# A change to a kernel

A Trainium2 kernel in Tile for eight cores. Each change is traced through the code before it is run; then its result is given, and at the end why.

## The inputs

From the reference program:

~~~python
kernel_name = 'mk_conv_seq_d2_conv_nchw512_r4_6c5825'
~~~

The reference program's inputs, by name, type and shape, before any split over the cores:

~~~text
x: bfloat16 [32, 128, 32, 32]
L0_conv_gn_w: bfloat16 [128]
L0_conv_gn_b: bfloat16 [128]
L0_conv_qkv_w: bfloat16 [384, 128]
L0_conv_qkv_b: bfloat16 [384]
L0_conv_proj_w: bfloat16 [128, 128]
L0_conv_proj_b: bfloat16 [128]
L1_conv_Wq: bfloat16 [16, 128]
L1_conv_bq: bfloat16 [16]
L1_conv_Wk: bfloat16 [16, 128]
L1_conv_bk: bfloat16 [16]
L1_conv_Wv: bfloat16 [128, 128]
L1_conv_bv: bfloat16 [128]
L1_conv_gamma: bfloat16 [1]
~~~

## The kernel

This version passes the check below. Lines that stand in the diff are not repeated here, as marked.

~~~python
from concourse import mybir
import concourse.bass as bass
from concourse.masks import make_identity
from concourse.libnrt import PhysicalAddress
from concourse.replica_groups import get_dma_mask_from_physical, logical_to_physical_core_id
BF = mybir.dt.bfloat16
F32 = mybir.dt.float32
FR = mybir.dt.float32r
ACTF = mybir.ActivationFunctionType
OP = mybir.AluOpType
AX = mybir.AxisListType
NB = 4
N = 1024
# ... lines 14 to 24 stand in the diff
    out = outs[0][:, :, :, :]
    x_in = ins["x"].rearrange("b c h w -> c b (h w)")
    out_all = out.rearrange("b c h w -> c b (h w)")
    out_v = out.rearrange("(r b) c h w -> b c r (h w)", r=8)
    from contextlib import ExitStack
    with ExitStack() as es:
        cst = es.enter_context(tc.sbuf_pool(name="cst", bufs=1))
# ... lines 32 to 40 stand in the diff
            xs.append(t)
        for arm in tc.SwitchCoreId([mybir.EngineType.SP], n=128):
            r0 = arm.logical % 8 * NB
            for b in range(NB):
                nc.sync.dma_start(out=xs[b][:], in_=x_in[:, r0 + b, :])
        w3 = cst.tile([C, 3, C], BF, name="w3")
        nc.scalar.dma_start(out=w3[:], in_=ins["L0_conv_qkv_w"].rearrange("(t p) c -> p t c", p=C))
        pw = cst.tile([C, C], BF, name="pw")
        nc.sync.dma_start(out=pw[:], in_=ins["L0_conv_proj_w"])
        vecs = cst.tile([C, 8], BF, name="vecs")
        nc.scalar.dma_start(out=vecs[:, 0:1], in_=col(ins["L0_conv_gn_w"]))
        nc.scalar.dma_start(out=vecs[:, 1:2], in_=col(ins["L0_conv_gn_b"]))
        nc.scalar.dma_start(out=vecs[:, 2:5], in_=ins["L0_conv_qkv_b"].rearrange("(t p) -> p t", p=C))
        nc.gpsimd.dma_start(out=vecs[:, 5:6], in_=col(ins["L0_conv_proj_b"]))
        nc.gpsimd.dma_start(out=vecs[:, 6:7], in_=col(ins["L1_conv_bv"]))
        nc.gpsimd.dma_start(out=vecs[:, 7:8], in_=ins["L1_conv_gamma"].unsqueeze(1).to_broadcast([C, 1]))
        wqk = cst.tile([16, 2, C], BF, name="wqk")
        nc.sync.dma_start(out=wqk[:, 0, :], in_=ins["L1_conv_Wq"])
        nc.sync.dma_start(out=wqk[:, 1, :], in_=ins["L1_conv_Wk"])
        wv1 = cst.tile([C, C], BF, name="wv1")
        nc.sync.dma_start(out=wv1[:], in_=ins["L1_conv_Wv"])
        bqk = cst.tile([C, 2], BF, name="bqk")
        nc.gpsimd.memset(bqk[:], 0.0)
# ... lines 64 to 116 stand in the diff
        a0 = cst.tile([C, C], BF, name="a0")
        nc.vector.tensor_scalar(a0[:], p0[:, 0:128], SCALE, None, OP.mult)
        u0 = cst.tile([C, 1], F32, name="u0")
        nc.vector.tensor_scalar(u0[:], p0[:, 128:129], SCALE, None, OP.mult)
        pT = sml.tile([C, 512], BF, name="sm")
        nc.tensor.transpose(pT[:, 0:128], pw[:], ident[:])
        nc.tensor.transpose(pT[:, 128:256], wv1[:], ident[:])
        nc.tensor.transpose(pT[:, 256:272], wqk[:, 0, :], ident[0:16, 0:16])
        nc.tensor.transpose(pT[:, 272:288], wqk[:, 1, :], ident[0:16, 0:16])
        pwT = cst.tile([C, C], BF, name="pwT")
        nc.vector.tensor_copy(pwT[:], pT[:, 0:128])
        wv1T = cst.tile([C, C], FR, name="wv1T")
        nc.vector.tensor_scalar(wv1T[:], pT[:, 128:256], vf[:, 7:8], None, OP.mult)
        wq4 = cst.tile([C, 4, 32], FR, name="wq4")
        wk4 = cst.tile([C, 4, 32], FR, name="wk4")
        zer = cst.tile([C, C], F32, name="zer")
        nc.gpsimd.memset(zer[:], 0.0)
        for w4, o in ((wq4, 256), (wk4, 272)):
            nc.vector.tensor_copy(w4[:].rearrange("p a b -> p (a b)"), zer[:])
            nc.vector.tensor_copy(w4[:, :, 1:17], pT[:, o:o + 16].unsqueeze(1).to_broadcast([C, 4, 16]))
        p1 = sml.tile([C, 512], F32, name="sm")
        nc.tensor.matmul(p1[:, 0:128], w3[:, 2, :], pwT[:], start=True, stop=True)
        nc.tensor.matmul(p1[:, 128:129], pwT[:], vecs[:, 4:5], start=True, stop=True)
        w2 = cst.tile([C, C], BF, name="w2")
        nc.vector.tensor_copy(w2[:], p1[:, 0:128])
        pbv = cst.tile([C, 1], F32, name="pbv")
        nc.vector.tensor_add(pbv[:], p1[:, 128:129], vf[:, 5:6])
        gbv = cst.tile([C, 1], F32, name="gbv")
        nc.vector.tensor_mul(gbv[:], vf[:, 6:7], vf[:, 7:8])
# ... lines 146 to 258 stand in the diff
        def send(cc, k):
            for arm in tc.SwitchCoreId([mybir.EngineType.Pool, mybir.EngineType.SP], n=128):
                rank = arm.logical % 8
                chip = arm.logical - rank
                home = logical_to_physical_core_id(chip)
                if rank == 0:
                    if k == 0:
                        cc.wait_entry_barrier(synchronizes=[r[:] for r in recv] + [fl[:]])
                    total = sum(bin(mask_of(logical_to_physical_core_id(chip + r), home)).count("1")
                                for r in range(1, 8))
                    if k == "flags":
                        continue
                    for kk in ([k - 1] if k else []) + ([k, "flags"] if k == 2 * NB - 1 else []):
                        if kk == "flags":
                            cc.wait_inc(cc.sems[2 * NB], total, acquire=[fl[:]])
                            continue
                        b, hh = divmod(kk, 2)
                        sl = slice(hh * HN, (hh + 1) * HN)
                        nc.sync.dma_start(out=out_v[b][:, 0, sl], in_=fins[b][:, sl])
                        cc.wait_inc(cc.sems[kk], total, acquire=[recv[b][:, :, sl]])
                        nc.sync.dma_start(out=out_v[b][:, 1:8, sl], in_=recv[b][:, :, sl])
                else:
                    pa = PhysicalAddress.from_phys(home)
                    kw = dict(pid=pa.pnc, routing_id=pa.rid, dma_engine_mask=mask_of(arm.pa.phys, home))
                    if k == "flags":
                        cc.remote_dma(fl[0:1, rank:rank + 1], okc[0:1, 1:2], remote_sem=cc.sems[2 * NB], **kw)
                        continue
# ... lines 286 to 414 stand in the diff
                    sl = slice(hh * HN, (hh + 1) * HN)
                    nc.tensor.matmul(p[:], w, src[:, sl], start=True, stop=True)
                    nc.scalar.activation(dst[:, sl], p[:], ACTF.Identity, bias=bias)
            def attend(qf, kk, src, w, resid, bias, dst):
                v = sp.tile([C, 8, C], BF, name="sv")
                for m in range(8):
                    p = spm.tile([C, HN], F32, name="spm")
                    nc.tensor.matmul(p[:, 0:C], src[:, m * C:(m + 1) * C], w, start=True, stop=True)
                    nc.vector.tensor_copy(v[:, m, :], p[:, 0:C])
                for j in range(8):
                    s = sps.tile([C, 2, HN], F32, name="ss")
                    for i in range(2):
                        nc.tensor.matmul(s[:, i, :], qf[:, j * C:(j + 1) * C], kk[:, i * HN:(i + 1) * HN],
                                         start=True, stop=True)
                    nm = sp.tile([C, 3], F32, name="snm")
                    nc.vector.tensor_reduce(nm[:, 0:1], s[:], AX.XY, OP.max, negate=True)
                    p = sp.tile([C, 8, C], BF, name="spr")
                    nc.scalar.activation(p[:].rearrange("p a b -> p (a b)"), s[:].rearrange("p a b -> p (a b)"),
                                         ACTF.Exp, bias=nm[:, 0:1])
                    nc.vector.tensor_reduce(nm[:, 1:2], p[:], AX.XY, OP.add)
                    nc.vector.reciprocal(nm[:, 2:3], nm[:, 1:2])
                    pt = spm.tile([C, 8, C], BF, name="spm")
                    for m in range(8):
                        nc.tensor.transpose(pt[:, m, :], p[:, m, :], ident[:])
                    ptt = sp.tile([C, 8, C], BF, name="spt")
                    nc.vector.tensor_copy(ptt[:], pt[:])
                    o = spm.tile([C, HN], F32, name="spm")
                    for m in range(8):
                        nc.tensor.matmul(o[:, 0:C], ptt[:, m, :], v[:, m, :], start=m == 0, stop=m == 7)
                    on = sp.tile([C, C], BF, name="son")
                    nc.vector.tensor_scalar(on[:], o[:, 0:C], nm[:, 2:3], None, OP.mult)
                    tr = spm.tile([C, 8, C], BF, name="spm")
                    nc.tensor.transpose(tr[:, 0, :], on[:], ident[:])
                    sl = slice(j * C, (j + 1) * C)
                    nc.vector.scalar_tensor_tensor(dst[:, sl], resid[:, sl], bias, tr[:, 0, :], OP.add, OP.add)
            t = sp.tile([C, N], BF, name="st")
            project(a0[:], h, t, u0[:])
            x1 = sp.tile([C, N], FR, name="sx1")
            attend(t, h, h, w2[:], x, pbv[:], x1)
            q = sp.tile([C, N], FR, name="sq4")
            k = sp.tile([C, N], FR, name="sk4")
            project(wq4f, x1, q, bqkf[:, 0:1])
            project(wk4f, x1, k, bqkf[:, 1:2])
            y = sp.tile([C, N], BF, name="sy")
            attend(q[0:32, :], k[0:32, :], x1, wv1T[:], x1[:].bitcast(F32), gbv[:], y)
            nc.sync.dma_start(out=out_all[:, bass.ds(ib, 1), :].rearrange("c b n -> c (b n)"), in_=y[:])
        inner.close()
        fs = cst.tile([1, 2], F32, name="fs")
        nc.vector.tensor_add(fl[0:1, 0:1], fl[0:1, 0:1], okc[0:1, 1:2])
        nc.vector.tensor_reduce(fs[:, 0:1], fl[:], AX.X, OP.add)
        fi = cst.tile([1, 1], mybir.dt.int32, name="fi")
        nc.vector.tensor_scalar(fi[:], fs[:, 0:1], float(9 * NB * N), None, OP.not_equal)
        flag = nc.values_load(fi[0:1, 0:1], min_val=0, max_val=1)
        with tc.If(flag != 0):
            with tc.sbuf_pool(name="sp", bufs=1) as sp, tc.psum_pool(name="sps", bufs=2) as sps, \
                    tc.psum_pool(name="spm", bufs=2) as spm:
                with tc.For_i(0, 8 * NB, 1) as ib:
                    safe_batch(ib, sp, sps, spm)
~~~

## The check

Each version is built for the chip and then run in the instruction-level simulator with its race detector on. The run must end, and the outputs must be finite and agree with the reference within bounds. A version can fail by a data race, a semaphore race, a deadlock, NaN or inf, wrong values, a read of memory that it has not written, or a refusal by the build. The simulator fills memory that was never written with NaN and refuses most reads of bytes that still belong to an earlier tile. Tile gives a tile its slot at its first write; tiles of one tag take their slots in the order in which the code first writes them, while other ready work may be reordered; a deadlock over slots is found when the kernel is built. The race detector takes semaphore waits and drains, with what follows from them, as order. Queue order serves between TensorE's matmuls and transposes, except in the row-tile case below; on another engine it does not order a compute instruction's write after an earlier compute instruction's read, whatever the distance. It also counts as data races, when nothing orders them, two engines on one PSUM bank and 32-partition quadrant, reads included; two matmuls from different row tiles of one tiling mode into one bank and quadrant; and two Pool instructions in which different Q7 cores both read or both write the same 16 partitions, the cores being counted from each operand's start partition. A wait on an engine's compute instruction covers its earlier compute instructions. Most reads of SBUF or PSUM bytes last written under another tensor's name are refused, padding included.

## Change 1, to the kernel above

~~~diff
--- before.py
+++ after.py
@@ -14,11 +14,97 @@
 C = 128
 HN = 512
 SAFE_LO, SAFE_HI = 1e-30, 1e30
+BANKS = {"ex": 3, "sm": 3}
+PRI = (0, 3, 1, 40, 6, 8)
 SCALE = float(C) ** -0.5
 def input_shard_spec():
     return {}
 def col(ap):
     return ap.unsqueeze(1)
+class Schedule:
+    LAT = 0.2
+    def __init__(self, slots):
+        self.ops = []
+        self.slots = slots
+    def op(self, eng, deps, emit, prio, alloc=None, release=(), lat=None, k32=0):
+        o = dict(eng=eng, deps=[d for d in deps if d is not None], emit=emit, prio=prio, alloc=alloc,
+                 release=list(release), lat=lat, k32=k32, end=None, start=None)
+        self.ops.append(o)
+        return o
+    def run(self):
+        engines = sorted({e for o in self.ops for e in o["eng"]})
+        free = {e: 0.0 for e in engines}
+        queue = {p: [0.0] * k for p, k in self.slots.items()}
+        head = {p: 0 for p in self.slots}
+        waiting = list(self.ops)
+        order = []
+        now = 0.0
+        lanes = 0.0
+        burst = 0
+        was32 = False
+        while waiting:
+            best = None
+            nxt = float("inf")
+            for o in waiting:
+                if any(d["end"] is None for d in o["deps"]):
+                    continue
+                t0 = max([0.0] + [d["end"] + (self.LAT if d["lat"] is None else d["lat"]) for d in o["deps"]])
+                if o["alloc"]:
+                    q = queue[o["alloc"]][head[o["alloc"]] % self.slots[o["alloc"]]]
+                    if q is None:
+                        continue
+                    t0 = max(t0, q)
+                for e in o["eng"]:
+                    t = max(t0, free[e])
+                    if t <= now:
+                        p = o["prio"]
+                        if e == "PE" and was32 and o["k32"] and burst + o["k32"] <= 4:
+                            p -= 1000
+                        if best is None or p < best[0]:
+                            best = (p, o, e)
+                    else:
+                        nxt = min(nxt, t)
+            if best is None:
+                assert nxt < float("inf"), "no work can start"
+                now = nxt
+                continue
+            _, o, e = best
+            dur = o["eng"][e]
+            o["start"] = now
+            end = now + dur
+            if e == "PE":
+                if o["k32"]:
+                    if was32 and burst + o["k32"] <= 4:
+                        burst += o["k32"]
+                        end = max(lanes, now + dur)
+                        free[e] = now + 0.03
+                    else:
+                        begin = max(now + (0 if was32 else 0.1), lanes if was32 else 0)
+                        end = begin + dur
+                        burst = o["k32"]
+                        free[e] = begin + 0.03
+                    lanes = end
+                    was32 = True
+                else:
+                    if was32:
+                        end = max(lanes, now) + 0.1 + dur
+                    was32 = False
+                    free[e] = end
+            else:
+                free[e] = end
+            o["end"] = end
+            if o["alloc"]:
+                p = o["alloc"]
+                o["slot"] = head[p] % self.slots[p]
+                queue[p][o["slot"]] = None
+                head[p] += 1
+            for r in o["release"]:
+                r["left"] = r.get("left", r.get("users", 1)) - 1
+                if r["left"] == 0:
+                    queue[r["alloc"]][r["slot"]] = end + self.LAT
+            waiting.remove(o)
+            order.append((o, e))
+        return order
 def kernel(tc, ins, outs):
     nc = tc.nc
     ins = {k: v[tuple(slice(None) for _ in v.shape)] for k, v in ins.items()}
@@ -32,9 +118,9 @@
         inner = es.enter_context(ExitStack())
         wk = inner.enter_context(tc.sbuf_pool(name="wk", bufs=2))
         pp = inner.enter_context(tc.sbuf_pool(name="pp", bufs=2))
-        big = inner.enter_context(tc.psum_pool(name="big", bufs=3))
+        big = inner.enter_context(tc.psum_pool(name="big", bufs=BANKS["ex"]))
         mxp = inner.enter_context(tc.psum_pool(name="mxp", bufs=1))
-        sml = inner.enter_context(tc.psum_pool(name="sml", bufs=3))
+        sml = inner.enter_context(tc.psum_pool(name="sml", bufs=BANKS["sm"]))
         xs = []
         for b in range(NB):
             t = cst.tile([C, N], BF, name=f"x{b}")
@@ -64,53 +150,62 @@
         for i, nm in enumerate(("L1_conv_bq", "L1_conv_bk")):
             for j in range(4):
                 nc.gpsimd.dma_start(out=bqk[32 * j + 1:32 * j + 17, i:i + 1], in_=col(ins[nm]))
+        identf = cst.tile([C, C], F32, name="identf")
+        make_identity(nc, identf[:])
         ident = cst.tile([C, C], BF, name="ident")
-        make_identity(nc, ident[:])
+        nc.vector.tensor_copy(ident[:], identf[:])
         g4 = cst.tile([C, 32, 4], F32, name="g4")
         nc.gpsimd.memset(g4[:], 0.25)
         nc.gpsimd.affine_select(out=g4[:], in_=g4[:], compare_op=OP.is_ge, fill=0.0, base=0,
                                 pattern=[[-4, 32], [0, 4]], channel_multiplier=1)
         nc.gpsimd.affine_select(out=g4[:], in_=g4[:], compare_op=OP.is_ge, fill=0.0, base=3,
                                 pattern=[[4, 32], [0, 4]], channel_multiplier=-1)
-        sel = cst.tile([C, 4, 32], BF, name="sel")
-        nc.gpsimd.memset(sel[:], 0.0)
-        nc.gpsimd.memset(sel[:, :, 0:1], 1.0)
         vf = cst.tile([C, 8], F32, name="vf")
         nc.vector.tensor_copy(vf[:], vecs[:])
         bqkf = cst.tile([C, 2], F32, name="bqkf")
         nc.vector.tensor_copy(bqkf[:], bqk[:])
         for j in range(4):
             nc.vector.memset(bqkf[32 * j:32 * j + 1, 1:2], 1.0)
-        mhalf = cst.tile([C, 1], F32, name="mhalf")
+        mhalf = cst.tile([C, NB], F32, name="mhalf")
         nc.gpsimd.memset(mhalf[:], -0.5)
-        hs = [None] * NB
-        def affine(x, pool, psum):
-            st = pool.tile([C, 2, 6], F32, name="st")
-            for i in range(2):
-                nc.vector.bn_stats(st[:, i, :], x[:, i * HN:(i + 1) * HN])
-            ms = pool.tile([C, 2], F32, name="ms")
-            nc.vector.bn_aggr(ms[:], st[:])
-            nc.vector.scalar_tensor_tensor(ms[:, 1:2], ms[:, 0:1], ms[:, 0:1], ms[:, 1:2], OP.mult, OP.add)
-            gp = psum.tile([C, 512], F32, name="spm" if psum.name == "spm" else "sm")
-            nc.tensor.matmul(gp[:, 0:2], g4[:].rearrange("p a b -> p (a b)"), ms[:], start=True, stop=True)
-            gm = pool.tile([C, 2], F32, name="gm")
-            nc.vector.tensor_copy(gm[:], gp[:, 0:2])
-            ve = pool.tile([C, 4], F32, name="ve")
-            nc.vector.tensor_mul(ve[:, 0:1], gm[:, 0:1], gm[:, 0:1])
-            nc.vector.scalar_tensor_tensor(ve[:, 1:2], gm[:, 1:2], 1e-5, ve[:, 0:1], OP.add, OP.subtract)
-            nc.gpsimd.tensor_tensor(ve[:, 2:3], ve[:, 1:2], mhalf[:], OP.pow)
-            ab = pool.tile([C, 3], F32, name="ab")
-            nc.vector.tensor_mul(ab[:, 0:1], ve[:, 2:3], vf[:, 0:1])
-            nc.vector.tensor_mul(ab[:, 1:2], gm[:, 0:1], ab[:, 0:1])
-            nc.vector.scalar_tensor_tensor(ab[:, 2:3], ab[:, 1:2], -1.0, vf[:, 1:2], OP.mult, OP.add)
-            return ab[:, 0:1], ab[:, 2:3]
-        def gnorm(lo, hi):
-            for b in range(lo, hi):
-                aa, bb = affine(xs[b], wk, sml)
-                h = cst.tile([C, N], BF, name=f"h{b}")
-                (nc.vector if b == 0 else nc.gpsimd).tensor_scalar(h[:], xs[b][:], aa, bb, OP.mult, OP.add)
-                hs[b] = h
-        gnorm(0, 1)
+        def affine(tiles, pool, psum, pname):
+            k = len(tiles)
+            ms, sq, gm, ve, rs, aa, bb = (pool.tile([C, NB, 2] if n in ("ms", "gm") else [C, NB], F32, name=n, bufs=1)
+                                          for n in ("ms", "sq", "gm", "ve", "rs", "aa", "bb"))
+            gp = []
+            def stats(i):
+                st = pool.tile([C, 2, 6], F32, name="st")
+                for hh in range(2):
+                    nc.vector.bn_stats(st[:, hh, :], tiles[i][:, hh * HN:(hh + 1) * HN])
+                nc.vector.bn_aggr(ms[:, i, :], st[:])
+            def square():
+                nc.vector.tensor_mul(sq[:, :k], ms[:, :k, 0], ms[:, :k, 0])
+                nc.vector.tensor_add(ms[:, :k, 1], ms[:, :k, 1], sq[:, :k])
+            def group():
+                gp.append(psum.tile([C, 512], F32, name=pname))
+                nc.tensor.matmul(gp[0][:, 0:2 * k], g4[:].rearrange("p a b -> p (a b)"),
+                                 ms[:, :k, :].rearrange("p a b -> p (a b)"), start=True, stop=True)
+            def variance():
+                nc.vector.tensor_copy(gm[:, :k, :], gp[0][:, 0:2 * k].rearrange("p (a b) -> p a b", b=2))
+                nc.vector.tensor_mul(sq[:, :k], gm[:, :k, 0], gm[:, :k, 0])
+                nc.vector.scalar_tensor_tensor(ve[:, :k], gm[:, :k, 1], 1e-5, sq[:, :k], OP.add, OP.subtract)
+            def root():
+                nc.gpsimd.tensor_tensor(rs[:, :k], ve[:, :k], mhalf[:, :k], OP.pow)
+            def coefs():
+                nc.vector.tensor_scalar(aa[:, :k], rs[:, :k], vf[:, 0:1], None, OP.mult)
+                nc.vector.tensor_mul(bb[:, :k], gm[:, :k, 0], aa[:, :k])
+                nc.vector.tensor_scalar(bb[:, :k], bb[:, :k], -1.0, vf[:, 1:2], OP.mult, OP.add)
+            return stats, square, group, variance, root, coefs, aa, bb
+        def affine_now(tiles, pool, psum, pname):
+            stats, square, group, variance, root, coefs, aa, bb = affine(tiles, pool, psum, pname)
+            for i in range(len(tiles)):
+                stats(i)
+            for f in (square, group, variance, root, coefs):
+                f()
+            return aa, bb
+        hs = [cst.tile([C, N], BF, name=f"h{b}") for b in range(NB)]
+        aa, bb = affine_now(xs[0:1], wk, sml, "sm")
+        nc.vector.tensor_scalar(hs[0][:], xs[0][:], aa[:, 0:1], bb[:, 0:1], OP.mult, OP.add)
         p0 = sml.tile([C, 512], F32, name="sm")
         nc.tensor.matmul(p0[:, 0:128], w3[:, 0, :], w3[:, 1, :], start=True, stop=True)
         nc.tensor.matmul(p0[:, 128:129], w3[:, 1, :], vecs[:, 2:3], start=True, stop=True)
@@ -146,113 +241,25 @@
         vts = [cst.tile([C, 8, C + 1], BF, name=f"vt{i}") for i in range(8)]
         for t in vts:
             nc.gpsimd.memset(t[:, :, C:C + 1], 1.0)
-        x1s = [None] * NB
+        x1s = [wk.tile([C, N], FR, name="x1", bufs=NB) for b in range(NB)]
         fins = xs
         rls = cst.tile([C, 2, NB, 8], F32, name="rls")
         wq4f = wq4[:].rearrange("p a b -> p (a b)")
         wk4f = wk4[:].rearrange("p a b -> p (a b)")
-        self_ = sel[:].rearrange("p a b -> p (a b)")
-        def values(lhs, rhs, vt, g, eng):
-            pv = sml.tile([C, 4, C], F32, name="sm")
-            for i in range(4):
-                m = g * 4 + i
-                nc.tensor.matmul(pv[:, i, :], lhs[:, m * C:(m + 1) * C], rhs[:], start=True, stop=True)
-            if eng is nc.scalar:
-                nc.scalar.copy(vt[:, g * 4:(g + 1) * 4, 0:C], pv[:])
-            else:
-                eng.tensor_copy(vt[:, g * 4:(g + 1) * 4, 0:C], pv[:])
-        class Attend:
-            def __init__(self, tag, b, lhsf, rhsf, vt, resid, bias, dst, rl):
-                self.tag, self.b, self.lhsf, self.rhsf, self.vt = tag, b, lhsf, rhsf, vt
-                self.resid, self.bias, self.dst, self.rl = resid, bias, dst, rl
-                self.ps = {}
-                self.o = {}
-            def scores(self, k):
-                hh, p = divmod(k, 4)
-                pt = pp.tile([C, 2, HN], BF, name=f"P{self.tag}{p}")
-                sps = []
-                for i in range(2):
-                    m = 2 * p + i
-                    sp = big.tile([C, HN], F32, name="bg")
-                    nc.tensor.matmul(sp[:], self.lhsf(m), self.rhsf(m, hh), start=True, stop=True)
-                    sps.append(sp)
-                for i in range(2):
-                    nc.scalar.activation(pt[:, i, :], sps[i][:], ACTF.Exp)
-                self.ps[hh, p] = pt
-            def av(self, q, part):
-                hh, j2 = divmod(q, 2)
-                if part == 0:
-                    self.avt = sml.tile([C, 2, C + 1], F32, name="sm")
-                j = 2 * j2 + part
-                for m in range(8):
-                    nc.tensor.matmul(self.avt[:, part, :], self.ps[hh, m // 2][:, m % 2, j * C:(j + 1) * C],
-                                     self.vt[:, m, :], start=m == 0, stop=m == 7)
-                if part == 1:
-                    if j2 == 0:
-                        self.o[hh] = wk.tile([C, 4, C], BF, name=f"o{self.tag}")
-                    rl = self.rl[:, 2 * q:2 * q + 2]
-                    nc.vector.reciprocal(rl, self.avt[:, :, C])
-                    nc.vector.tensor_tensor(self.o[hh][:, 2 * j2:2 * j2 + 2, :], self.avt[:, :, 0:C],
-                                            rl.unsqueeze(2).to_broadcast([C, 2, C]), OP.mult)
-            def back(self, hh):
-                tr = sml.tile([C, 4, C], BF, name="sm")
-                for j in range(4):
-                    nc.tensor.transpose(tr[:, j, :], self.o[hh][:, j, :], ident[:])
-                sl = slice(hh * HN, (hh + 1) * HN)
-                nc.vector.scalar_tensor_tensor(self.dst[:, sl], self.resid[:, sl], self.bias[:],
-                                               tr[:].rearrange("p a b -> p (a b)"), OP.add, OP.add)
-        class Max:
-            def __init__(self, b):
-                self.b, self.x1, self.vt = b, x1s[b], vts[4 + b]
-                self.q4 = wk.tile([C, N], FR, name="q4", bufs=2)
-                self.k4 = wk.tile([C, N], FR, name="k4", bufs=3)
-                self.nm = wk.tile([C, 8], F32, name="nm")
-                self.q4b = wk.tile([C, N], FR, name="q4b", bufs=3)
-                self.dg = wk.tile([C, 8, C], BF, name="dg")
-            def qk(self, hh):
-                sl = slice(hh * HN, (hh + 1) * HN)
-                for w4, dst, i in ((wk4f, self.k4, 1), (wq4f, self.q4, 0)):
-                    pq = sml.tile([C, HN], F32, name="sm")
-                    nc.tensor.matmul(pq[:], w4, self.x1[:, sl], start=True, stop=True)
-                    nc.scalar.activation(dst[:, sl], pq[:], ACTF.Identity, bias=bqkf[:, i:i + 1])
-            def smax(self, j):
-                sp = mxp.tile([C, 2, HN], F32, name="mx")
-                for i in range(2):
-                    g = 32 * (2 * (j % 2) + i)
-                    nc.tensor.matmul(sp[:, i, :], self.q4[g:g + 32, j * C:(j + 1) * C],
-                                     self.k4[g:g + 32, i * HN:(i + 1) * HN], start=True, stop=True)
-                nc.vector.tensor_reduce(self.nm[:, j:j + 1], sp[:], AX.XY, OP.max, negate=True)
-                nc.gpsimd.tensor_scalar(self.dg[:, j, :], ident[:], self.nm[:, j:j + 1], None, OP.mult)
-            def sel(self, hh):
-                pr = sml.tile([C, HN], F32, name="sm")
-                nc.tensor.matmul(pr[:], self_, self.dg[:, hh * 4:hh * 4 + 4, :].rearrange("p a b -> p (a b)"),
-                                 start=True, stop=True)
-                sl = slice(hh * HN, (hh + 1) * HN)
-                nc.vector.tensor_tensor(self.q4b[:, sl], self.q4[:, sl].bitcast(F32), pr[:], OP.add)
-            def lf(self, m):
-                g = 32 * (m % 4)
-                return self.k4[g:g + 32, m * C:(m + 1) * C]
-            def rf(self, m, hh):
-                g = 32 * (m % 4)
-                return self.q4b[g:g + 32, hh * HN:(hh + 1) * HN]
-        def make_t(b, hh, t):
-            pt = sml.tile([C, HN], F32, name="sm")
-            nc.tensor.matmul(pt[:], a0[:], hs[b][:, hh * HN:(hh + 1) * HN], start=True, stop=True)
-            nc.scalar.activation(t[:, hh * HN:(hh + 1) * HN], pt[:], ACTF.Identity, bias=u0[:])
         fl = cst.tile([1, 8], F32, name="fl")
         nc.vector.memset(fl[:], float(NB * N))
         okc = cst.tile([C, 2], F32, name="okc")
         ok = cst.tile([C, 2, NB * 8], F32, name="ok")
         onec = cst.tile([C, 1], F32, name="onec")
         nc.vector.memset(onec[:], 1.0)
-        def count_safe():
+        def safe_rows():
             r0 = rls[:, 0, :, :].rearrange("p a b -> p (a b)")
             nc.vector.tensor_scalar(ok[:, 0, :], r0, SAFE_LO, None, OP.is_ge)
             nc.vector.scalar_tensor_tensor(ok[:, 1, :], r0, SAFE_HI, ok[:, 0, :], OP.is_le, OP.mult)
             nc.vector.tensor_reduce(okc[:, 0:1], ok[:, 1, :], AX.X, OP.add)
-            cp = sml.tile([C, 512], F32, name="sm")
-            nc.tensor.matmul(cp[0:1, 0:1], okc[:, 0:1], onec[:], start=True, stop=True)
-            nc.vector.tensor_copy(okc[0:1, 1:2], cp[0:1, 0:1])
+        def count_safe(box):
+            box.append(sml.tile([C, 512], F32, name="sm"))
+            nc.tensor.matmul(box[0][0:1, 0:1], okc[:, 0:1], onec[:], start=True, stop=True)
         recv = [cst.tile([C, 7, N], BF, name=f"recv{b}") for b in range(NB)]
         def mask_of(src, dst):
             return get_dma_mask_from_physical(src, dst)
@@ -286,129 +293,180 @@
                     b, hh = divmod(k, 2)
                     sl = slice(hh * HN, (hh + 1) * HN)
                     cc.remote_dma(recv[b][:, rank - 1, sl], fins[b][:, sl], remote_sem=cc.sems[k], **kw)
-        done = {}
-        step = [0]
-        def ready(u, lag=1):
-            return u in done and done[u] + lag <= step[0]
-        att0, att1, mx = {}, {}, {}
-        def prep(b):
-            t = wk.tile([C, N], BF, name="t")
-            x1s[b] = wk.tile([C, N], FR, name="x1", bufs=4)
-            h = hs[b]
-            att0[b] = Attend("a", b, lambda m: h[:, m * C:(m + 1) * C], lambda m, hh: t[:, hh * HN:(hh + 1) * HN],
-                             vts[b], xs[b], pbv, x1s[b], rls[:, 0, b, :])
-            return t
-        ts = {0: prep(0)}
         cc = inner.enter_context(tc.collective(replica_groups=[list(range(8))],
                                                shared_outs=[r[:] for r in recv] + [fl[:]], sems=2 * NB + 1))
+        sch = Schedule({"ex": BANKS["ex"], "mx": 1, "sm": BANKS["sm"], "Pa": 16, "Pb": 16})
+        engine = {"ACT": nc.scalar, "DVE": nc.vector}
+        lane = [0]
+        def row(k):
+            lane[0] = (lane[0] + 1) % 4
+            return slice(32 * lane[0], 32 * lane[0] + 32)
+        def add(e, dst, src, bias):
+            if e == "ACT":
+                nc.scalar.activation(dst, src, ACTF.Identity, bias=bias)
+            else:
+                nc.vector.tensor_scalar(dst, src, bias, None, OP.add)
+        def copy(e, dst, src):
+            if e == "ACT":
+                nc.scalar.copy(dst, src)
+            else:
+                nc.vector.tensor_copy(dst, src)
+        def half(hh):
+            return slice(hh * HN, (hh + 1) * HN)
+        def through(pname, pe_dur, pe_deps, pe_emit, ev, ev_emit, prio, tile=(HN, F32), ev_deps=(), lat=None):
+            box = []
+            def first(e):
+                shape, dt = tile
+                box.append(sml.tile([C] + (list(shape) if isinstance(shape, tuple) else [shape]), dt, name="sm"))
+                pe_emit(box[0])
+            a = sch.op({"PE": pe_dur}, pe_deps, first, prio, alloc="sm")
+            z = sch.op(ev, [a] + list(ev_deps), lambda e: ev_emit(e, box[0]), prio, release=[a], lat=lat)
+            return z
+        ADD = {"ACT": 0.571, "DVE": 0.663}
+        CPY = {"ACT": 0.478, "DVE": 0.598}
+        def mm_proj(w, src, hh):
+            return lambda ps: nc.tensor.matmul(ps[:], w, src[:, half(hh)], start=True, stop=True)
+        def values(src, w, vt, g, deps, prio):
+            def pe(ps):
+                for i in range(4):
+                    m = g * 4 + i
+                    nc.tensor.matmul(ps[:, i, :], src[:, m * C:(m + 1) * C], w[:], start=True, stop=True)
+            return through("sm", 0.28, deps, pe, CPY, lambda e, ps: copy(e, vt[:, g * 4:g * 4 + 4, 0:C], ps[:]), prio,
+                           tile=((4, C), F32))
+        def attend(tag, b, score, score_deps, k32, vt, vdeps, resid, bias, dst, rl, prio):
+            res, norms = [], []
+            for hh in range(2):
+                pts, exps = {}, []
+                for m in range(8):
+                    box = []
+                    def pe_h(e, m=m, box=box, hh=hh):
+                        box.append(big.tile([C, HN], F32, name="bg"))
+                        score(box[0], m, hh)
+                    def act(e, m=m, box=box, pts=pts):
+                        pts[m] = pp.tile([C, HN], BF, name=f"P{tag}", bufs=16)
+                        nc.scalar.activation(pts[m][:], box[0][:], ACTF.Exp)
+                    a = sch.op({"PE": 0.27}, score_deps(m, hh), pe_h, prio + 10 * hh + m * 0.1, alloc="ex", k32=k32)
+                    x = sch.op({"ACT": 0.478}, [a], act, prio + 10 * hh + m * 0.1, alloc="P" + tag, release=[a])
+                    exps.append(x)
+                ob = []
+                nrm = []
+                for x in exps:
+                    x["users"] = 4
+                for j2 in range(2):
+                    box = []
+                    parts = []
+                    for part in range(2):
+                        def pe(e, part=part, j2=j2, box=box, pts=pts):
+                            if part == 0:
+                                box.append(sml.tile([C, 2, C + 1], F32, name="sm"))
+                            j = 2 * j2 + part
+                            for m in range(8):
+                                nc.tensor.matmul(box[0][:, part, :], pts[m][:, j * C:(j + 1) * C], vt[:, m, :],
+                                                 start=m == 0, stop=m == 7)
+                        parts.append(sch.op({"PE": 0.53}, exps + vdeps + parts, pe, prio + 10 * hh + 5 + j2 * 0.2 - part * 3,
+                                            alloc="sm" if part == 0 else None, release=exps,
+                                            lat=0.0 if part == 0 else None))
+                    def norm(e, j2=j2, box=box, ob=ob, hh=hh):
+                        if j2 == 0:
+                            ob.append(wk.tile([C, 4, C], BF, name=f"o{tag}"))
+                        q = 2 * hh + j2
+                        r = rl[:, 2 * q:2 * q + 2]
+                        nc.vector.reciprocal(r, box[0][:, :, C])
+                        nc.vector.tensor_tensor(ob[0][:, 2 * j2:2 * j2 + 2, :], box[0][:, :, 0:C],
+                                                r.unsqueeze(2).to_broadcast([C, 2, C]), OP.mult)
+                    nrm.append(sch.op({"DVE": 0.53}, [parts[1]], norm, prio + 10 * hh + 5 + j2 * 0.2 - 3,
+                                      release=[parts[0]]))
+                norms += nrm
+                def pe_b(ps, ob=ob):
+                    for j in range(4):
+                        nc.tensor.transpose(ps[:, j, :], ob[0][:, j, :], ident[:])
+                def back(e, ps, hh=hh):
+                    nc.vector.scalar_tensor_tensor(dst[:, half(hh)], resid[:, half(hh)], bias[:],
+                                                   ps[:].rearrange("p a b -> p (a b)"), OP.add, OP.add)
+                res.append(through("sm", 0.28, nrm, pe_b, {"DVE": 0.663}, back, prio + 10 * hh + 2, tile=((4, C), BF)))
+            return res, norms
+        gstats, gsquare, ggroup, gvariance, groot, gcoefs, gaa, gbb = affine(xs[1:], wk, sml, "sm")
+        hdone = [None] * NB
+        gs = [sch.op({"DVE": 1.25}, [], lambda e, i=i: gstats(i), 60) for i in range(NB - 1)]
+        g1 = sch.op({"DVE": 0.35}, gs, lambda e: gsquare(), 60)
+        g2 = sch.op({"PE": 0.1}, [g1], lambda e: ggroup(), 60, alloc="sm")
+        g3 = sch.op({"DVE": 0.5}, [g2], lambda e: gvariance(), 60, release=[g2])
+        g4_ = sch.op({"POOL": 0.4}, [g3], lambda e: groot(), 60)
+        g5 = sch.op({"DVE": 0.5}, [g4_], lambda e: gcoefs(), 60)
+        for b in range(1, NB):
+            hdone[b] = sch.op({"POOL": 1.5}, [g5], lambda e, b=b: nc.gpsimd.tensor_scalar(
+                hs[b][:], xs[b][:], gaa[:, b - 1:b], gbb[:, b - 1:b], OP.mult, OP.add), 60 + b)
+        norm0 = []
+        for b in range(NB):
+            P0 = 100 * b
+            t = wk.tile([C, N], BF, name="t", bufs=NB)
+            ts = [through("sm", 0.27, [hdone[b]], mm_proj(a0[:], hs[b], hh), ADD,
+                          lambda e, ps, hh=hh, t=t: add(e, t[:, half(hh)], ps[:], u0[:]), P0 + PRI[0] + hh * 5) for hh in range(2)]
+            vs = [values(hs[b], w2, vts[b], g, [hdone[b]], P0 + PRI[1] + g) for g in range(2)]
+            def score0(ps, m, hh, b=b, t=t):
+                nc.tensor.matmul(ps[:], hs[b][:, m * C:(m + 1) * C], t[:, half(hh)], start=True, stop=True)
+            x1d, nn = attend("a", b, score0, lambda m, hh, ts=ts: [ts[hh]], 0, vts[b], vs, xs[b], pbv, x1s[b],
+                             rls[:, 0, b, :], P0 + PRI[2])
+            norm0 += nn
+            P1 = P0 + PRI[3]
+            x1 = x1s[b]
+            q4 = [wk.tile([C, HN], FR, name=f"q4{hh}", bufs=NB) for hh in range(2)]
+            k4 = wk.tile([C, N], FR, name="k4", bufs=NB)
+            nm = wk.tile([C, 8], F32, name="nm")
+            qd, kd = [], []
+            for hh in range(2):
+                kd.append(through("sm", 0.27, [x1d[hh]], mm_proj(wk4f, x1, hh), ADD,
+                                  lambda e, ps, hh=hh, k4=k4: add(e, k4[:, half(hh)], ps[:], bqkf[:, 1:2]), P1))
+                qd.append(through("sm", 0.27, [x1d[hh]], mm_proj(wq4f, x1, hh), ADD,
+                                  lambda e, ps, hh=hh, q4=q4: add(e, q4[hh][:], ps[:], bqkf[:, 0:1]), P1 + 1))
+            ws = [values(x1, wv1T, vts[4 + b], g, [x1d[g]], P1 + PRI[4] + g) for g in range(2)]
+            dmas = []
+            for hh in range(2):
+                mxs = []
+                for j in range(4):
+                    box = []
+                    def pe(e, box=box, hh=hh, j=j, q4=q4, k4=k4):
+                        box.append(mxp.tile([C, 2, HN], F32, name="mx"))
+                        for i in range(2):
+                            g = row(0)
+                            nc.tensor.matmul(box[0][:, i, :], q4[hh][g, j * C:(j + 1) * C], k4[g, half(i)],
+                                             start=True, stop=True)
+                    def mx(e, box=box, hh=hh, j=j, nm=nm):
+                        nc.vector.tensor_reduce(nm[:, 4 * hh + j:4 * hh + j + 1], box[0][:], AX.XY, OP.max, negate=True)
+                    a = sch.op({"PE": 0.28}, kd + [qd[hh]], pe, P1 + 2 + 5 * hh + j * 0.1, alloc="mx", k32=2)
+                    mxs.append(sch.op({"DVE": 1.131}, [a], mx, P1 + 2 + 5 * hh + j * 0.1, release=[a]))
+                tm = wk.tile([4, C], FR, name="tm", bufs=4)
+                def pe_t(ps, hh=hh, nm=nm):
+                    nc.tensor.transpose(ps[0:4, :], nm[:, 4 * hh:4 * hh + 4], identf[:])
+                cp = through("sm", 0.12, mxs, pe_t, {"ACT": 0.2, "DVE": 0.2},
+                             lambda e, ps, tm=tm: copy(e, tm[:], ps[0:4, :]), P1 - 20, tile=(C, F32))
+                def spread(e, hh=hh, tm=tm, q4=q4):
+                    for j in range(4):
+                        nc.sync.dma_start(out=q4[hh][32 * j:32 * j + 1, :].bitcast(F32).rearrange("p (a c) -> (p a) c", a=4),
+                                          in_=tm[:].bitcast(F32))
+                dmas.append(sch.op({"SP": 0.3}, [cp], spread, 0, lat=2.3))
+            def score1(ps, m, hh, q4=q4, k4=k4):
+                g = row(0)
+                nc.tensor.matmul(ps[:], k4[g, m * C:(m + 1) * C], q4[hh][g, :], start=True, stop=True)
+            fin, _ = attend("b", b, score1, lambda m, hh, dmas=dmas: [dmas[hh]], 1, vts[4 + b], ws, x1[:].bitcast(F32),
+                            gbv, fins[b], rls[:, 1, b, :], P1 + PRI[5])
+            for hh in range(2):
+                sch.op({"POOL": 0.2}, [fin[hh]], lambda e, k=2 * b + hh: send(cc, k), 0)
+        box = []
+        f1 = sch.op({"DVE": 0.4}, norm0, lambda e: safe_rows(), 300)
+        f2 = sch.op({"PE": 0.1}, [f1], lambda e: count_safe(box), 300, alloc="sm")
+        f3 = sch.op({"DVE": 0.1}, [f2], lambda e: nc.vector.tensor_copy(okc[0:1, 1:2], box[0][0:1, 0:1]), 300, release=[f2])
+        f4 = sch.op({"POOL": 0.2}, [f3], lambda e: send(cc, "flags"), 0)
+        order = sch.run()
         with tc.manual_schedule(engines={mybir.EngineType.PE, mybir.EngineType.Activation, mybir.EngineType.DVE}):
-            for hh in range(2):
-                make_t(0, hh, ts[0])
-                done["T", 0, hh] = -5
-            for g in range(2):
-                values(hs[0], w2, vts[0], g, nc.vector)
-                done["V", 0, g] = -5
-            gn_done = False
-            kl, ke = 0, 0
-            avq, todo = [], []
-            for b in range(NB):
-                if b:
-                    todo += [("T", b, 0), ("T", b, 1), ("V", b, 0), ("V", b, 1)]
-            def can(u):
-                k, b, i = u
-                if k in ("T", "V"):
-                    return kl >= 8 * (b - 1) + 4 and gn_done
-                if k == "B0":
-                    return ready(("A0", b, 2 * i + 1))
-                if k == "B1":
-                    return ready(("A1", b, 2 * i + 1))
-                if k == "QK":
-                    return ready(("B0", b, i))
-                if k == "W":
-                    return ready(("B0", b, i))
-                if k == "SM":
-                    return ready(("QK", b, 1)) and (i == 0 or ("SM", b, i - 1) in done)
-                if k == "FL":
-                    return ready(("A0", NB - 1, 3))
-                if k == "SEL":
-                    return ready(("SM", b, 4 * i + 3))
-            def run(u):
-                k, b, i = u
-                done[u] = step[0]
-                if k == "T":
-                    if i == 0:
-                        ts[b] = prep(b)
-                    make_t(b, i, ts[b])
-                elif k == "V":
-                    values(hs[b], w2, vts[b], i, nc.vector)
-                elif k == "B0":
-                    att0[b].back(i)
-                elif k == "B1":
-                    att1[b].back(i)
-                    send(cc, 2 * b + i)
-                elif k == "QK":
-                    if i == 0:
-                        mx[b] = Max(b)
-                    mx[b].qk(i)
-                elif k == "W":
-                    values(x1s[b], wv1T, vts[4 + b], i, nc.vector)
-                elif k == "SEL":
-                    mx[b].sel(i)
-                elif k == "FL":
-                    count_safe()
-                    send(cc, "flags")
-            todo += [(k, b, i) for b in range(NB) for k in ("B0", "QK", "W", "SEL", "B1") for i in range(2)]
-            todo.append(("FL", 0, 0))
-            sms = [("SM", b, i) for b in range(NB) for i in range(8)]
-            while todo or avq or kl < 8 * NB or ke < 8 * NB:
-                if kl < 8 * NB and ready(("T", kl // 8, 1), 0):
-                    b = kl // 8
-                    att0[b].scores(kl % 8)
-                    kl += 1
-                    if kl % 4 == 0:
-                        hh = (kl // 4 + 1) % 2
-                        avq += [(step[0], "A0", b, 2 * hh), (step[0], "A0", b, 2 * hh + 1)]
-                if not gn_done and kl >= 2:
-                    gnorm(1, NB)
-                    gn_done = True
-                avs = []
-                if avq and avq[0][0] < step[0]:
-                    avs.append(avq.pop(0)[1:])
-                def av(u, part):
-                    (att0 if u[0] == "A0" else att1)[u[1]].av(u[2], part)
-                for u in avs:
-                    av(u, 0)
-                if sms and can(sms[0]):
-                    u = sms.pop(0)
-                    mx[u[1]].smax(u[2])
-                    done[u] = step[0]
-                if ke < 8 * NB and ready(("SEL", ke // 8, (ke % 8) // 4)):
-                    b = ke // 8
-                    if ke % 8 == 0:
-                        att1[b] = Attend("b", b, mx[b].lf, mx[b].rf, vts[4 + b], x1s[b][:].bitcast(F32), gbv,
-                                         fins[b], rls[:, 1, b, :])
-                    att1[b].scores(ke % 8)
-                    ke += 1
-                    if ke % 4 == 0:
-                        hh = (ke // 4 + 1) % 2
-                        avq += [(step[0], "A1", b, 2 * hh), (step[0], "A1", b, 2 * hh + 1)]
-                for u in avs:
-                    av(u, 1)
-                    done[u] = step[0]
-                n = 0
-                for u in list(todo):
-                    if n < 3 and can(u):
-                        run(u)
-                        todo.remove(u)
-                        n += 1
-                step[0] += 1
-                assert step[0] < 1000
+            for o, e in order:
+                o["emit"](e)
         def safe_batch(ib, sp, sps, spm):
             x = sp.tile([C, N], BF, name="sx")
             nc.sync.dma_start(out=x[:], in_=x_in[:, bass.ds(ib, 1), :].rearrange("c b n -> c (b n)"))
-            aa, bb = affine(x, sp, spm)
+            aa, bb = affine_now([x], sp, spm, "spm")
             h = sp.tile([C, N], BF, name="sh")
-            nc.vector.tensor_scalar(h[:], x[:], aa, bb, OP.mult, OP.add)
+            nc.vector.tensor_scalar(h[:], x[:], aa[:, 0:1], bb[:, 0:1], OP.mult, OP.add)
             def project(w, src, dst, bias, eng=nc.scalar):
                 for hh in range(2):
                     p = spm.tile([C, HN], F32, name="spm")
~~~

### Trace

1. The hunks, in order.
 - `BANKS`, `PRI` and class `Schedule` are added: a host-side list scheduler with modelled slots for ex, mx, sm, Pa and Pb.
 - The `big` and `sml` bufs stay 3 and 3, and `mxp` stays 1.
 - `identf` (F32) is added and `ident` is copied from it. `sel` goes, `mhalf` widens to [C,4], and `affine` now handles several batches, with `ms, sq, gm, ve, rs, aa, bb` at bufs=1.
 - `hs` is preallocated, as are four `x1s`. `Attend`, `Max`, `values` and `make_t` go, and `count_safe` is split.
 - The step loop is replaced by `sch.op` records and one emission loop. The loop's new tiles are `q40`/`q41`, `tm`, `Pa` and `Pb`, while `k4` and `t` now have bufs=NB. The max now enters `q4` through SP DMAs.
 - `safe_batch` calls `affine_now`.

2. PSUM space. `big` takes 3 banks. One `mx` tile is [C,2,512] F32, 4 KiB, so 2 banks. `sml` takes 3, making 8 of 8. The tile for the transposed maximum, [C,128] F32, fits one bank. In the safe path `sps` takes 2x2 and `spm` 2 banks, 6 in all, after `inner.close()`. SBUF per partition in `wk`: `q4` 2x2 KiBx4 = 16, `k4` 16, `t` 8 and `tm` 2 KiB, 42 in all, against 8+12+12+4+4 = 40 KiB of removed q4, k4, q4b, dg and t. The P tags keep 32 KiB. Growth is small.

3. Group norm. With k=1, `stats(0)` writes `ms[:,0,:]`, `square` reads `ms[:, :1, 0]`, and `group` reads columns 0:2; nothing unwritten is read. With k=3, `stats(0..2)` write three pairs, and the matmul reads 6 columns into `gp[0][:, 0:6]`, which `variance` copies as 3x2. `ve` is E[x²]+1e-5−mean² and `bb` is −mean·aa+vf[:,1], the old arithmetic. Could the second set's bufs=1 tiles wait on the first set for ever? The first set's last reader, the `tensor_scalar` into `hs[0]`, is issued before the scheduled part, so its releases stand ahead.

4. Does each lambda see the right objects at emission? `pe_h`, `act`, `pe`, `norm`, `pe_t`, `spread`, `score0` and `score1` bind their loop variables as defaults. `mm_proj` and `values` bind through call arguments. The lambda for f2 uses the kernel's `box`, and the last assignment is `box = []` just before f1, which f3 reads too. `g4_` avoids overwriting the tile `g4`, which `safe_batch` still needs.

5. Is `ob[0]` ever read before it exists? For one half, j2=0 part 0 has priority +5 and part 1 +2; j2=1 part 0 has +5.2. All wait for the same eight exps. The order is therefore part 0, part 1 (latency 0.0), then j2=1. Norm j2=0 becomes ready first and has the lower priority number, so it appends the tile.

6. Slot order for sm, first trips: an allocation sets `queue[p][slot] = None`, and the slot is eligible again only once its releasing op has been scheduled. The fourth sm tile therefore follows, in emission order, the reader of the first. That reader depends on ops already emitted. `Pa`: a half takes 8 of 16 slots; `users` is 4, and four av parts each release all eight, so `left` goes 4,3,2,1,0. The third half reuses slots 0..7 only after that. Exps waiting for P slots can hold all three ex banks, but the avs that free P slots need only sm and the value tiles, whose chain never asks for ex.

7. Tags that the scheduler does not model include `oa`, `ob` (2 bufs), `nm` (2) and `tm` (4). Could the third `oa` be written before the first one's transposes are emitted? The third half needs eight more exps at 0.478 each after the second half, while `pe_b` of the first is ready 0.2 after its norms with priority +2. `nm` of batch b+2 comes after a whole further batch, and `tm`'s fifth copy likewise after two batches. No cycle appears.

8. Row tiles. `row` returns 32:64, 64:96, 96:128, 0:32 and repeats. The two maximum matmuls use different row tiles but banks `box[0][:, 0, :]` and `[:, 1, :]`. The next j waits on the DVE reduce, which waited on both matmuls. Each `score1` has its own `bg` bank, and its successor in that bank waits on the ACT exp. The skill's row-tile collision needs one bank and quadrant at once; `release=[a]`, together with Tile's slot wait, excludes it. av parts 0 and 1 share a bank, but part 1's `start` comes only after part 0's group is complete, so cleared written-bits harm nothing.

9. The maximum path. `q4` row 32j starts as 0: column 0 of `wq4` is zero, and `bqk` is memset to 0.0 there. `k4` row 32j is 1 from `bqkf[32 * j:32 * j + 1, 1:2]`. The reduce over [C,2,512] with negate gives −max per query in `nm[:, 4*hh+j]`. The transpose of [C,4] with `identf` fills `ps[0:4,:]`, where row j holds queries j·128..+127, and `tm` takes just those four rows. Each of four DMAs puts tm row a at columns 128a of partition 32j. `score1` then adds 1·(−max), the effect that `sel` and `q4b` had. Rounding of the maximum is common to numerator and sum, so it cancels.

10. Is the destination legal? `q4[hh][32j:32j+1,:]` as `"p (a c) -> (p a) c"`: the row is 512 elements, p has count 1, and a steps 128 four times, so the merged dim steps 128 elements, less than a row. The skill states that a compute engine's dim 0 must step one row. For DMA it says the DGE takes the partition from dim 0 and warns against later dims that step partitions; for a dim 0 that steps less than a row the Trainium skill does not say. Flat indexing gives partition 32j, columns 0..511, the intended bytes. Both sides are bitcast to F32, so there is no cast that would need SWDGE. `tm` being FR means the values were written as float32r first. This place stays open but shows no failure.

11. Ordering of that DMA: it overwrites row 0 after the maximum matmuls read it. The op depends on `cp`, hence on all four `mxs`, and Tile adds the waits. hh=1 has its own tile `q41`. `score1` on lane j reads partition 32j, which DMA j wrote, so Tile waits there.

12. Sends. `send(cc, 0)` through 7 follow `fin` in batch order, because P1 of batch b (100b+40) precedes batch b+1's phase. On rank 0, SP may sit behind a wait for k−1 with spread DMAs queued after it. The other ranks' sends printed here wait on nothing from rank 0 beyond entry, so it ends. The flags op needs all `norm0`, hence `rls[:,0]` is fully written before `safe_rows`.

13. Weighing: slots, banks, lifetimes and arithmetic close. The riskiest new access is the spread DMA's in-row dim 0; flat indexing and the `.bitcast(F32)` on both sides support it, though a build refusal or wrong addressing remains possible. The forecast is a pass.

Verdict before the run: it passes the check (chance of passing: 66 in 100).

### Result

The version was refused by the build.

~~~text
ValueError: I-1219: neuron-cc cannot compile the DMA traced at kernel.py:529. Its destination access pattern on q40_778 is [[128, 4], [1, 128]] ([step, count] in elements, after Bass reshaped it to match the other side), starting at element 0. Dim 0 has a step of 128, but dim 0 on SB visits partitions, which are 512 elements apart in this tensor. To stay inside one partition, make that partition dim 0 with a count of 1 and put the steps in later dims, for example tile[p : p + 1, :].rearrange("o (a b) -> o a b", b=...). To visit several partitions, step a multiple of 512 elements, or issue one DMA for each step of dim 0.
~~~

## Trying a fix

The message refuses the destination of the DMA in `spread`. `q40_778` is `q4[0]`, a [C, 512] tile, so neighbouring partitions are 512 elements apart. The row slice followed by `rearrange("p (a c) -> (p a) c", a=4)` merges a partition count of 1 with four steps of 128, which gives [[128, 4], [1, 128]]. Dim 0 must visit partitions, and 128 is no multiple of 512. Flat indexing, on which step 10 leaned, does not make this legal. The source `tm[:]` does walk four partitions in its dim 0. A repair must carry four source partitions into one destination partition with a legal dim 0 on both sides. Splitting by `a` does this with [1, 128] on each side, whereas a leading count of 1 on both would push the source's partition step into a later dim. No other printed DMA merges an in-row step into dim 0 on SBUF.

~~~diff
--- before.py
+++ after.py
@@ -443,6 +443,7 @@
                 def spread(e, hh=hh, tm=tm, q4=q4):
                     for j in range(4):
-                        nc.sync.dma_start(out=q4[hh][32 * j:32 * j + 1, :].bitcast(F32).rearrange("p (a c) -> (p a) c", a=4),
-                                          in_=tm[:].bitcast(F32))
+                        for a in range(4):
+                            nc.sync.dma_start(out=q4[hh][32 * j:32 * j + 1, a * C:(a + 1) * C].bitcast(F32),
+                                              in_=tm[a:a + 1, :].bitcast(F32))
                 dmas.append(sch.op({"SP": 0.3}, [cp], spread, 0, lat=2.3))
             def score1(ps, m, hh, q4=q4, k4=k4):
~~~

Each DMA now copies one row of 128 F32 elements from partition a to columns 128a of partition 32j, so both patterns are plain slices. The sixteen writes per half are disjoint and cover the four bias rows once. Tile orders each after the reads by the maximum matmuls and before `score1`. No memory is added, while the count rises to 128 small DMAs. The main risk is a second fault in the new schedule that the build refusal hid. Chance of passing: 70 in 100.

The patched version passed the check.

The run confirms that the build accepts one [1, 128] row per DMA, and that outputs and races pass the check; the patched version was not run on a chip. The patch cures the fault for the check: the same bytes reach the same rows of `q4`, with no order added. It gives up the form of one DMA per lane, since each `spread` now issues sixteen DMAs where four stood.

## Why change 1 failed

The rule that decides the case stands in the message: dim 0 of a DMA's SBUF access pattern visits partitions, so, as the message puts it, to visit several it steps whole rows, and steps inside a row belong in later dims. Before the change no such DMA existed: `sel` brought the maxima in with a matmul and a `tensor_tensor` into `q4b`, whose slices were plain.

On a chip. The build refuses this version, so no program exists and nothing reaches a chip.

The trace in hindsight. Step 10 had the fault in hand and closed it wrongly. It worked out that "the merged dim steps 128 elements, less than a row", then said "Flat indexing gives partition 32j, columns 0..511, the intended bytes", and left the place open with no failure shown. Step 13 named a build refusal as possible, yet leaned on the same flat reading for a pass.

The flat reading was assumed without a check. The step had just cited the Trainium skill for the rule that the partition of a DMA comes from dim 0, and that rule spoke against it: a dim 0 that steps less than a row cannot name partitions. The step found the right line and arithmetic but drew the opposite conclusion.

Step 6 also overstates one point, without harm. The chain of the value tiles does ask for `ex` in the second attention: `ws` depends on `x1d`, which comes from the first attention. Its `score1` waits through `dmas` and `kd` for both halves of `x1d`, so that part of the chain is done before any `Pb` slot is taken.

The patched version keeps the rest of the change as it was, and it passed, so no other place in the new schedule fails the check.

To carry over. When a DMA on an SBUF tile uses a rearrange that merges a free dim into the partition dim, compute dim 0's step in elements and compare it with the tile's row length. Unless it is a whole number of rows, expect a refusal, even if the flat bytes are the intended ones.
